# A change to a kernel

A Trainium2 kernel in raw Bass. Each change is traced through the code before it is run; then its result is given, and at the end why.

## The inputs

From the reference program:

~~~python
kernel_name = 'mk_flamingo_gated_d1_seqx_r8_b3ad37'
~~~

The reference program's inputs, by name, type and shape:

~~~text
x: float32 [4, 256, 256]
ctx_1024: float32 [4, 256, 128]
g_xattn: float32 [1]
g_ffn: float32 [1]
L0_xattn_in_proj_w: float32 [256, 128]
L0_xattn_conv_w: float32 [256, 4]
L0_xattn_conv_b: float32 [256]
L0_xattn_x_proj_w: float32 [40, 256]
L0_xattn_dt_proj_w: float32 [256, 8]
L0_xattn_dt_proj_b: float32 [256]
L0_xattn_A_log: float32 [256, 16]
L0_xattn_D: float32 [256]
L0_ffn_gate_w: float32 [8, 256]
L0_ffn_shared_wg: float32 [352, 256]
L0_ffn_shared_wu: float32 [352, 256]
L0_ffn_shared_wd: float32 [256, 352]
L0_ffn_exp_wg: float32 [8, 176, 256]
L0_ffn_exp_wu: float32 [8, 176, 256]
L0_ffn_exp_wd: float32 [8, 256, 176]
~~~

## The kernel

This version passes the check below. Parts that the changes do not touch are left out, as marked.

~~~python
from contextlib import ExitStack
import numpy as np
import concourse.bass as bass
from concourse import mybir
F32 = mybir.dt.float32
BF16 = mybir.dt.bfloat16
U32 = mybir.dt.uint32
ALU = mybir.AluOpType
ACT = mybir.ActivationFunctionType
P = 128
B, L, D = 4, 256, 256
DM, DI, DS, DC, DR = 128, 256, 16, 4, 8
EH = DI // P
LH = L // P
KT = D // P
NE, FF = 8, 176
NU = NE + 2
FCAT = NU * FF
FB = (FCAT + P - 1) // P
LASTF = FCAT - (FB - 1) * P
SCALE = 2.5
EPS = 1e-5
# ... lines 23 to 26 left out
PC_ALOG = PC_D + EH
PC_GX = PC_ALOG + EH * DS
PC_GF = PC_GX + 1
PC_IOTA = PC_GF + 1
NPC = PC_IOTA + NE
# ... lines 32 to 86 stand in the diff
def mixer(nc, ctxT, x, params, w_in, w_x, w_dt, w_gate, w_up, w_down, ident_in, sel_in, out):
    order = schedule()
    with ExitStack() as stack:
        def sb(name, shape, dt=F32):
            return stack.enter_context(nc.sbuf_tensor(name, shape, dt))
        def ps(name, shape, dt=F32):
            return stack.enter_context(nc.psum_tensor(name, shape, dt))
        def sem(name):
            return stack.enter_context(nc.semaphore(name))
        ctx_sb = sb("ctx_sb", [P, B, L])
        x_sb = sb("x_sb", [P, B, LH, D])
        par = sb("par", [P, NPC])
# ... lines 99 to 101 left out
        wg = sb("wg", [P, KT, NE])
        wup = sb("wup", [P, KT, NU, 2 * FF])
        wdn = sb("wdn", [P, FB, D])
        ident = sb("ident", [P, P])
        sel = sb("sel", [P, 2 * DS, P], BF16)
        cwh = sb("cwh", [P, EH * DC + EH])
        aneg = sb("aneg", [P, EH * DS])
        aexp = sb("aexp", [P, EH * DS])
        gtanh = sb("gtanh", [P, 2])
        gates = sb("gates", [P, 2])
        minus_half = sb("minus_half", [P, B * LH])
        zst = sb("zst", [P, B * LH, 6])
        zmv = sb("zmv", [P, B * LH, 2])
        zve = sb("zve", [P, B * LH])
        zrs = sb("zrs", [P, B * LH])
        zn = sb("zn", [P, LH, L])
        zt = sb("zt", [P, LH, L])
        sz = sb("sz", [P, 2, LH, L])
# ... lines 120 to 124 left out
        parts = sb("parts", [XROWS, 2, L], BF16)
# ... lines 126 to 130 left out
        drel = sb("drel", [P, EH, L])
        dy = sb("dy", [P, EH, L])
        dnc = sb("dnc", [P, EH, L])
        dsum = sb("dsum", [P, EH, L])
        delta = sb("delta", [P, 2, EH, L])
# ... lines 136 to 146 stand in the diff
        mv2 = sb("mv2", [P, LH, 2])
        ve2 = sb("ve2", [P, LH])
        rs2 = sb("rs2", [P, LH])
        hn = sb("hn", [P, LH, D])
        hnT = sb("hnT", [P, 2, KT, L])
        rex = sb("rex", [P, LH * NE])
        rs1 = sb("rs1", [P, LH * NE])
        score = sb("score", [P, LH * NE])
        top = sb("top", [P, LH, 8])
        topi = sb("topi", [P, LH, 8], U32)
        topf = sb("topf", [P, LH, 2])
        den = sb("den", [P, LH])
        rden = sb("rden", [P, LH])
        topw = sb("topw", [P, LH, 2])
        pick = sb("pick", [P, LH, 2, NE])
        wtok = sb("wtok", [P, 2, LH, NE])
        tg = sb("tg", [P, 2, FF])
        ag = sb("ag", [P, 2, FF])
        hcat = sb("hcat", [P, 2, FCAT])
# ... lines 166 to 172 stand in the diff
        psD = ps("psD", [P, 2, D])
        d_par, d_ctx0, d_ctx, d_win, d_wx = sem("d_par"), sem("d_ctx0"), sem("d_ctx"), sem("d_win"), sem("d_wx")
        d_wdt, d_id, d_sel, d_x0, d_x = sem("d_wdt"), sem("d_id"), sem("d_sel"), sem("d_x0"), sem("d_x")
        d_wg, d_wup, d_wdn = sem("d_wg"), sem("d_wup"), sem("d_wdn")
# ... lines 177 to 183 stand in the diff
        s_xdbl, s_xd, s_hi, s_rest, s_parts = sem("s_xdbl"), sem("s_xd"), sem("s_hi"), sem("s_rest"), sem("s_parts")
# ... lines 185 to 191 stand in the diff
                                                       sem("s_rex"), sem("s_rt"), sem("s_w"))
        s_up, s_tanh, s_ag, s_mul, s_tr, s_ht, s_dn, s_fin = (sem("s_up"), sem("s_tanh"), sem("s_ag"), sem("s_mul"),
# ... lines 194 to 207 stand in the diff
                return []
            t, j = divmod(u0, NU)
            return [NG * t + g for g in range(NG) if group_last_unit(g) == j]
        block = stack.enter_context(nc.Block())
        @block.sync
        def _(sp):
            sp.dma_start(ctx_sb[:, 0, :], ctxT[:, 0, :]).then_inc(d_ctx0, 16)
            sp.dma_start(wx[:, :, :], w_x).then_inc(d_wx, 16)
            sp.dma_start(sel[0:XROWS, :, :], sel_in).then_inc(d_sel, 16)
            sp.dma_start(x_sb[:, 0], x[0].rearrange("(h p) d -> p h d", p=P)).then_inc(d_x0, 16)
            sp.dma_start(ctx_sb[:, 1:B, :], ctxT[:, 1:B, :]).then_inc(d_ctx, 16)
            for b in range(1, B):
                sp.dma_start(x_sb[:, b], x[b].rearrange("(h p) d -> p h d", p=P)).then_inc(d_x, 16)
            sp.dma_start(wg[:, :, :], w_gate).then_inc(d_wg, 16)
            for k in range(KT):
# ... lines 223 to 225 left out
            for task, i in order:
# ... lines 227 to 229 left out
                elif task == "dt" and i >= 1:
# ... lines 231 to 233 left out
                    sp.dma_start(bb[:, i % 2], brows[i].unsqueeze(0).broadcast_to([P, DS, L])).then_inc(d_bb, 16)
                elif task in ("gate", "flush"):
                    for unit in ([i] if task == "gate" else range(UNITS, UNITS + 4)):
                        for g in groups_after(unit, 4):
                            t, q = divmod(g, NG)
                            if q == NG - 1:
                                b, h = divmod(t, LH)
                                sp.wait_ge(s_fin, t + 1)
                                sp.dma_start(out[b, h * P:(h + 1) * P, :], outb[:, t % 2, :]).then_inc(d_out[t % 2], 16)
            for q in d_out:
                sp.wait_ge(q, 16 * B * LH // 2)
        @block.tensor
        def _(pe):
            psM_read = []
            def take_misc(reader, value):
                if psM_read:
                    pe.wait_ge(*psM_read.pop())
                psM_read.append((reader, value))
            def spread_b(k):
                b = 2 * k // DS
                take_misc(s_bb, k + 1)
                pe.wait_ge(s_parts, b + 1)
                for i in range(2):
                    last = pe.matmul(psM[:, i * L:(i + 1) * L], sel[0:XROWS, (2 * k + i) % DS, :], parts[:, b % 2, :],
                                     start=True, stop=True)
                last.then_inc(s_bps, 1)
            for task, i in order:
                if task == "project":
# ... lines 262 to 267 left out
                    for h in range(EH):
                        last = pe.matmul(psM[:, h * L:(h + 1) * L], win[:, h * P:(h + 1) * P], ctx_sb[:, i, :],
                                         start=True, stop=True)
                    last.then_inc(s_xin, 1)
                elif task == "xproj":
# ... lines 273 to 276 left out
                    for h in range(EH):
                        last = pe.matmul(psM[0:XM, 0:L], wx[:, h, :], u[:, i % 2, h, :], start=(h == 0), stop=(h == EH - 1))
                    last.then_inc(s_xdbl, 1)
                elif task == "dt":
# ... lines 281 to 284 left out
                    for h in range(EH):
                        last = pe.matmul(psM[:, h * L:(h + 1) * L], wdt[XROWS:XM, h * P:(h + 1) * P],
                                         xdbl[XROWS:XM, :], start=True, stop=True)
                    last.then_inc(s_dtp, 1)
                elif task == "spread_b":
                    if i == 0:
# ... lines 291 to 324 stand in the diff
                elif task == "logits":
                    take_misc(s_rex, i + 1)
# ... lines 327 to 335 stand in the diff
                    for unit in ([i] if task == "up" else range(UNITS, UNITS + 4)):
                        if unit < UNITS:
                            t, j = divmod(unit, NU)
# ... lines 339 to 345 stand in the diff
                                last = pe.matmul(psU[:, unit % 2, 0:2 * FF], hnT[:, b % 2, k, lh * P:(lh + 1) * P],
                                                 wup[:, k, j, :], start=(k == 0), stop=(k == KT - 1))
                            last.then_inc(s_up, 1)
                        for g in groups_after(unit, 2):
                            t, q = divmod(g, NG)
                            take_misc(s_ht, g + 1)
                            pe.wait_ge(s_mul, unit - 1)
                            for f in range(*GROUPS[q]):
                                m = P if f < FB - 1 else LASTF
                                c = (f - GROUPS[q][0]) * P
                                last = pe.transpose(psM[0:m, c:c + P], hcat[:, t % 2, f * P:f * P + m], ident[:, :])
                            last.then_inc(s_tr, 1)
                        for g in groups_after(unit, 3):
                            t, q = divmod(g, NG)
# ... lines 360 to 363 left out
                            if q == 0 and t == 0:
                                pe.wait_ge(s_ys, 1)
                            pe.wait_ge(s_ht, g + 1)
                            for f in range(*GROUPS[q]):
                                m = P if f < FB - 1 else LASTF
                                c = (f - GROUPS[q][0]) * P
                                last = pe.matmul(psD[:, 0, :], hT[0:m, g % HT_RING, c:c + P], wdn[0:m, f, :],
                                                 start=(f == 0), stop=(f == FB - 1))
                            last.then_inc(s_dn, 1)
        @block.scalar
        def _(act):
            act.dma_start(par[:, :], params).then_inc(d_par, 16)
            act.dma_start(win[:, :], w_in).then_inc(d_win, 16)
# ... lines 377 to 393 stand in the diff
                act.copy(bb[:, 0, 2 * k:2 * k + 2, :].rearrange("p s l -> p (s l)"), psM[:, :]).then_inc(s_bb, 1)
            for task, i in order:
                if task == "load":
                    act.wait_ge(d_par, 16)
                    act.activation(gtanh[:, :], par[:, PC_GX:PC_GX + 2], ACT.Tanh).then_inc(s_gt, 1)
                    act.activation(aexp[:, :], par[:, PC_ALOG:PC_ALOG + EH * DS], ACT.Exp).then_inc(s_aexp, 1)
                elif task == "project_out":
# ... lines 401 to 405 left out
                    for h in range(EH):
                        act.activation(xh[:, i % 2, h, :], psM[:, h * L:(h + 1) * L], ACT.Identity,
                                       scale=Wh[:, h, DC - 1:DC],
# ... lines 409 to 411 left out
                    act.copy(xraw[:, :, :].rearrange("p h l -> p (h l)"), psM[:, :]).then_inc(s_xh, 1)
# ... lines 413 to 417 left out
                elif task == "xproj_out":
# ... lines 419 to 424 left out
                    act.copy(xdbl[0:XM, :], psM[0:XM, 0:L]).then_inc(s_xd, 1)
                    if i >= 2:
                        act.wait_ge(s_cps, DS * (i - 1))
# ... lines 428 to 430 left out
                    act.copy(parts[:, i % 2, :], xdbl[0:XROWS, :]).then_inc(s_hi, 1)
                elif task == "dt_out":
# ... lines 433 to 435 left out
                    for h in range(EH):
                        act.activation(dabs[:, h, :], psM[:, h * L:(h + 1) * L], ACT.Abs,
                                       bias=par[:, PC_DTB + h:PC_DTB + h + 1]).then_inc(s_soft, 1)
                    for h in range(EH):
                        last = act.activation(drel[:, h, :], psM[:, h * L:(h + 1) * L], ACT.Relu,
                                              bias=par[:, PC_DTB + h:PC_DTB + h + 1])
                        last.then_inc(s_soft, 1)
                elif task == "softplus":
                    act.preload_act_table_set("natural_log_exp_and_others")
                    act.wait_ge(s_soft, 6 * i + 2)
                    act.activation(dexp[:, :, :], dabs[:, :, :], ACT.Exp, scale=-1.0).then_inc(s_soft, 1)
                    act.wait_ge(s_soft, 6 * i + 5)
# ... lines 448 to 454 stand in the diff
                elif task == "spread_b":
                    copy_b(i)
                elif task == "first":
                    exps(0)
                elif task == "scan":
                    if i + 1 < B * DS:
                        exps(i + 1)
                elif task == "z_gate":
                    act.wait_ge(s_zn, LH * (i + 1))
                    if i >= 1:
# ... lines 465 to 479 stand in the diff
                            act.wait_ge(s_up, unit + 1)
                            if unit >= 2:
                                act.wait_ge(s_ag, unit - 1)
                            act.activation(tg[:, unit % 2, :], psU[:, unit % 2, 0:FF], ACT.Tanh,
                                           scale=0.5).then_inc(s_tanh, 1)
                        for g in groups_after(unit, 2):
# ... lines 486 to 489 left out
                            full = sum(1 for f in range(*GROUPS[q]) if f < FB - 1) * P
                            last = act.copy(hT[:, g % HT_RING, 0:full], psM[:, 0:full])
                            if q == NG - 1:
                                last = act.copy(hT[0:LASTF, g % HT_RING, full:full + P], psM[0:LASTF, full:full + P])
                            last.then_inc(s_ht, 1)
        @block.vector
        def _(dve):
            links = [0]
            def link(ins):
                links[0] += 1
                ins.then_inc(s_chain, 1)
                dve.wait_ge(s_chain, links[0])
# ... lines 502 to 507 stand in the diff
                dst = hcat[:, t % 2, j * FF:(j + 1) * FF]
                up = psU[:, unit % 2, FF:2 * FF]
                if j < 2:
# ... lines 511 to 523 stand in the diff
                    dve.wait_ge(s_gt, 1)
                    dve.tensor_scalar(gates[:, :], gtanh[:, :], 0.5, None, ALU.mult).then_inc(s_gates, 1)
                    dve.wait_ge(s_aexp, 1)
                    dve.tensor_scalar(aneg[:, :], aexp[:, :], -1.0, None, ALU.mult).then_inc(s_aneg, 1)
                elif task in ("tap0", "tap1", "tap2"):
# ... lines 529 to 533 left out
                    for h in range(EH):
                        if k >= 1:
                            dve.wait_ge(s_tap, EH * ((DC - 1) * i + k - 1) + h + 1)
                        dve.scalar_tensor_tensor(xh[:, i % 2, h, back:L], xraw[:, h, 0:L - back],
                                                 Wh[:, h, k:k + 1], xh[:, i % 2, h, back:L],
                                                 ALU.mult, ALU.add).then_inc(s_tap, 1)
                elif task == "silu_u":
                    dve.wait_ge(s_tu, i + 1)
                    if i >= 2:
                        dve.wait_ge(s_uD, EH * (i - 1))
                    dve.scalar_tensor_tensor(u[:, i % 2], tu[:, :, :], 1.0, xh[:, i % 2], ALU.add,
                                             ALU.mult).then_inc(s_u, 1)
                elif task == "split":
                    dve.wait_ge(s_hi, i + 1)
                    m1, m2 = 2 * 2 * DS, 2 * DS
                    dve.tensor_tensor(rest1[:, :], xdbl[0:m1, :], parts[0:m1, i % 2, :], ALU.subtract).then_inc(s_rest, 1)
                    dve.wait_ge(s_rest, i + 1)
                    link(dve.tensor_copy(parts[0:m1, i % 2, :], rest1[:, :]))
                    link(dve.tensor_tensor(rest2[:, :], rest1[0:m2, :], parts[0:m2, i % 2, :], ALU.subtract))
                    dve.tensor_copy(parts[0:m2, i % 2, :], rest2[:, :]).then_inc(s_parts, 1)
                elif task == "delta":
                    dve.wait_ge(s_soft, 6 * i + 5)
                    link(dve.tensor_scalar(dy[:, :, :], dexp[:, :, :], 1.0, None, ALU.add))
                    link(dve.scalar_tensor_tensor(dnc[:, :, :], dy[:, :, :], -1.0, dexp[:, :, :], ALU.add, ALU.subtract))
                    link(dve.tensor_tensor(dsum[:, :, :], drel[:, :, :], dnc[:, :, :], ALU.subtract))
                    dve.wait_ge(s_soft, 6 * i + 6)
                    if i >= 2:
                        dve.wait_ge(s_dA, DS * (i - 1))
                        dve.wait_ge(s_dbu, DS * (i - 1))
                    dve.tensor_tensor(delta[:, i % 2], dln[:, :, :], dsum[:, :, :], ALU.add).then_inc(s_delta, 1)
# ... lines 564 to 583 stand in the diff
                    if i == 1:
                        dve.wait_ge(d_x, 16 * (B - 1))
                    for h in range(LH):
                        dve.bn_stats(zst[:, i * LH + h, :], x_sb[:, i, h, :]).then_inc(s_zst, 1)
                    dve.wait_ge(s_zst, LH * (i + 1))
                    for h in range(LH):
                        dve.bn_aggr(zmv[:, i * LH + h, :], zst[:, i * LH + h, :]).then_inc(s_zmv, 1)
                elif task == "z_norm":
# ... lines 592 to 595 left out
                    for h in range(LH):
                        c = i * LH + h
                        dve.tensor_scalar(zn[:, h, :], x_sb[:, i, h, :], zmv[:, c, 0:1], zrs[:, c:c + 1],
                                          ALU.subtract, ALU.mult).then_inc(s_zn, 1)
                elif task == "z_gate":
                    dve.wait_ge(s_zt, i + 1)
# ... lines 602 to 663 stand in the diff
                    for unit in ([i] if task == "gate" else range(UNITS, UNITS + 4)):
                        if unit < UNITS:
                            dve.wait_ge(s_tanh, unit + 1)
                            dve.scalar_tensor_tensor(ag[:, unit % 2, :], tg[:, unit % 2, :], 1.0,
                                                     psU[:, unit % 2, 0:FF], ALU.add, ALU.mult).then_inc(s_ag, 1)
                        for g in groups_after(unit, 4):
                            t, q = divmod(g, NG)
                            if q == NG - 1:
                                b, lh = divmod(t, LH)
                                dve.wait_ge(s_dn, g + 1)
                                if t >= 2:
                                    dve.wait_ge(d_out[t % 2], 16 * (t // 2))
                                dve.scalar_tensor_tensor(outb[:, t % 2, :], psD[:, 0, :], gates[:, 1:2],
                                                         x2[:, b, lh, :], ALU.mult, ALU.add).then_inc(s_fin, 1)
# ... lines 678 to 712 stand in the diff
                        pool.wait_ge(s_mh, 1)
                    c = slice(i * LH, (i + 1) * LH)
                    pool.tensor_scalar(zve[:, c], zmv[:, c, 1], EPS, None, ALU.add).then_inc(s_zve, 1)
# ... lines 716 to 727 stand in the diff
    from concourse.bass_utils import run_bass_kernel_spmd
    a = {k: np.asarray(v) for k, v in inputs.items()}
    def halves(w):
        return w.reshape(w.shape[0], -1, P).transpose(2, 1, 0)
    def channels(w):
        return w.reshape(EH, P, -1).transpose(1, 0, 2).reshape(P, -1)
    params = np.concatenate([
        channels(a["L0_xattn_conv_w"]), channels(a["L0_xattn_conv_b"]), channels(a["L0_xattn_dt_proj_b"]),
        channels(a["L0_xattn_D"]), channels(a["L0_xattn_A_log"]),
        np.broadcast_to(a["g_xattn"].reshape(1, 1), (P, 1)), np.broadcast_to(a["g_ffn"].reshape(1, 1), (P, 1)),
        np.broadcast_to(np.arange(NE, dtype=np.float32), (P, NE))], axis=1)
# ... lines 739 to 742 left out
    rows = np.arange(XROWS) % (2 * DS)
    arrays = {
# ... lines 745 to 751 left out
        "w_up": both.reshape(NU, 2 * FF, KT, P).transpose(3, 2, 0, 1),
        "w_down": np.concatenate([a["L0_ffn_shared_wd"].T, a["L0_ffn_exp_wd"].transpose(0, 2, 1).reshape(NE * FF, D)]),
        "ident": np.eye(P, dtype=np.float32),
        "sel": np.broadcast_to((rows[:, None] == np.arange(2 * DS))[:, :, None], (XROWS, 2 * DS, P)).astype(ml_dtypes.bfloat16),
# ... lines 756 to 758 left out
    args = [nc.dram_tensor(k, v.shape, mybir.dt.from_np(v.dtype), kind="ExternalInput").ap() for k, v in arrays.items()]
    out = nc.dram_tensor("out_0", (B, L, D), F32, kind="ExternalOutput").ap()
    mixer(nc, *args, out)
    return run_bass_kernel_spmd(nc, [arrays], core_ids=[0]).results[0]["out_0"]
~~~

## The check

Each version is built for the chip and then run in the instruction-level simulator with its race detector on. The run must end, and the outputs must be finite and agree with the reference within bounds. A version can fail by a data race, a semaphore race, a deadlock, NaN or inf, wrong values, a read of memory that it has not written, or a refusal by the build. The simulator fills memory that was never written with NaN and refuses most reads of bytes that still belong to an earlier tile.

## Change 1, to the kernel above

~~~diff
--- before.py
+++ after.py
@@ -32,55 +32,79 @@
 XROWS = 3 * 2 * DS
 XM = XROWS + DR
 DA_RING, DBU_RING, PROD_RING, HT_RING = 2, 3, 3, 3
+STEPS = B * DS
+SPLIT = (0, B - 1)
+PARTS = [(b, lo, lo + n) for b in range(B) for n in ([1] if b in SPLIT else [LH]) for lo in range(0, LH, n)]
+W = EH * L
 UNITS = B * LH * NU
-FIRST_UNIT = 6
+FIRST_UNIT = 5
+UNITS_PER_STEP = (1.0, 1.3, 1.3, 1.3, 1.0)
 GROUPS = [(0, 4), (4, 8), (8, 12), (12, FB)]
 NG = len(GROUPS)
 def group_last_unit(g):
     return (min(GROUPS[g][1] * P, FCAT) - 1) // FF
+def part_end(p):
+    b, lo, hi = PARTS[p]
+    return b * DS + hi * DS // LH
+def part_of(m):
+    return next(p for p in range(len(PARTS)) if m < part_end(p))
+def step_range(m):
+    b, n = divmod(m, DS)
+    if b not in SPLIT:
+        return b, n, 1, 0, L
+    half, k = divmod(n, DS // LH)
+    return b, LH * k, LH, half * P, (half + 1) * P
+def expert_schedule():
+    at, room, step = {}, 0.0, 0
+    for unit in range(UNITS):
+        t = unit // NU
+        first = next(part_end(p) for p, (b, lo, hi) in enumerate(PARTS) if t < b * LH + hi) + FIRST_UNIT
+        while step < first or room < 1.0:
+            step += 1
+            room = min(room, 1.0) + UNITS_PER_STEP[min(step // DS, B)]
+        room -= 1.0
+        at.setdefault(step, []).append(unit)
+    return at
 def schedule():
-    steps = B * DS
     before = {3: (["project"], ["project_out"], []), 4: ([], [], ["tap0"]), 5: ([], [], ["tap1"]),
               6: ([], [], ["tap2"]), 7: ([], ["tanh_u"], ["silu_u"]), 8: (["xproj"], ["xproj_out"], []),
               9: (["dt"], ["dt_out"], ["split"]), 10: ([], ["softplus"], []), 11: ([], ["skip"], ["delta"])}
     behind = {1: ([], [], ["gate_y"]), 2: (["to_tokens"], [], ["residual"]), 3: ([], [], ["norm"]),
               4: (["to_features"], ["to_features_out"], []), 5: (["logits"], ["logits_out"], []), 6: ([], [], ["route"])}
-    z = {0: ["z_stats"], 12: ["z_norm"], 14: ["z_gate"]}
     order = [("load", 0)]
     for n in sorted(before):
         order += [(t, 0) for part in before[n] for t in part]
-    order += [("first", 0), ("spread_b", 0)]
-    unit_at = {}
-    for u in range(UNITS):
-        b, j = divmod(u, LH * NU)
-        unit_at.setdefault(DS * (b + 1) + FIRST_UNIT + j * DS // (LH * NU), []).append(u)
-    for s in range(DS * (B + 1) + FIRST_UNIT + DS):
+    order += [("first", 0), ("spread_b", 0), ("spread_b", 1)]
+    unit_at = expert_schedule()
+    for s in range(max(max(unit_at), STEPS + max(behind)) + 1):
         b, n = divmod(s, DS)
         units = unit_at.get(s, [])
         if units:
             order.append(("up", units[0]))
-        if 1 <= s <= steps:
-            order.append(("spread_c", s - 1))
+        if s < STEPS:
+            order.append(("spread_c", s))
         if units:
             order.append(("gate", units[0]))
         fill, read, follow = [], [], []
-        for table, of in ((behind, b - 1), (before, b + 1)):
-            if 0 <= of < B and n in table:
-                for a, part in zip((fill, read, follow), table[n]):
+        for table, of, k in [(behind, p, s - part_end(p)) for p in range(len(PARTS))] + [(before, b + 1, n)]:
+            if k in table and (table is behind or of < B):
+                for a, part in zip((fill, read, follow), table[k]):
                     a += [(t, of) for t in part]
-        if b < B and n in z:
-            follow += [(t, b) for t in z[n]]
+        if b < B:
+            z = {0: "z_stats", 4: "z_norm", 6: "z_gate"} if b in SPLIT else {0: "z_stats", 12: "z_norm", 14: "z_gate"}
+            if n in z:
+                follow.append((z[n], b))
         order += fill
-        if s < steps:
+        if s < STEPS:
             order.append(("scan", s))
         if units:
             order.append(("mul", units[0]))
         order += read
-        if 1 <= s <= steps:
+        if 1 <= s <= STEPS:
             order.append(("prod", s - 1))
         order += follow
-        if s % 2 == 0 and s + 2 < DS:
-            order.append(("spread_b", s // 2 + 1))
+        if 2 <= s + 2 < DS // 2:
+            order.append(("spread_b", s + 2))
         for u in units[1:]:
             order += [("up", u), ("gate", u), ("mul", u)]
     return order + [("flush", UNITS)]
@@ -136,11 +160,12 @@
         du = sb("du", [P, 2, EH, L])
         uD = sb("uD", [P, 2, EH, L])
         bb = sb("bb", [P, 2, DS, L])
-        dbu = sb("dbu", [P, DBU_RING, EH, L])
-        hs = sb("hs", [P, 2, EH, L])
-        prod = sb("prod", [P, PROD_RING, EH, L])
-        acc = sb("acc", [P, 2, EH, L])
-        ysum = sb("ysum", [P, EH, L])
+        dbu = sb("dbu", [P, DBU_RING, W])
+        hs = sb("hs", [P, 2, W])
+        prod = sb("prod", [P, PROD_RING, W])
+        acc = sb("acc", [P, 2, W])
+        carry = sb("carry", [P, DS // LH, LH * EH])
+        ysum = sb("ysum", [P, EH, P])
         yg = sb("yg", [P, EH, L])
         x2 = x_sb
         st2 = sb("st2", [P, LH, 6])
@@ -166,7 +191,7 @@
         hT = sb("hT", [P, HT_RING, 4 * P])
         outb = sb("outb", [P, 2, D])
         brows = nc.dram_tensor("brows", (B, DS, L), F32).ap()
-        psA = ps("psA", [P, DA_RING, EH, L])
+        psA = ps("psA", [P, DA_RING, W])
         psC = ps("psC", [P, 2, 512])
         psM = ps("psM", [P, 512])
         psU = ps("psU", [P, 2, 512])
@@ -177,7 +202,7 @@
         d_brow, d_bb = sem("d_brow"), sem("d_bb")
         d_out = [sem("d_out0"), sem("d_out1")]
         s_half, s_aexp, s_aneg, s_gt, s_gates = sem("s_half"), sem("s_aexp"), sem("s_aneg"), sem("s_gt"), sem("s_gates")
-        s_mh, s_zero = sem("s_mh"), sem("s_zero")
+        s_mh, s_zero, s_odd = sem("s_mh"), sem("s_zero"), sem("s_odd")
         s_zst, s_zmv, s_zve, s_zrs, s_zn, s_zt, s_sz = (sem("s_zst"), sem("s_zmv"), sem("s_zve"), sem("s_zrs"),
                                                        sem("s_zn"), sem("s_zt"), sem("s_sz"))
         s_xin, s_xh, s_tap, s_tu, s_u = sem("s_xin"), sem("s_xh"), sem("s_tap"), sem("s_tu"), sem("s_u")
@@ -185,7 +210,8 @@
         s_dtp, s_soft, s_del, s_delta, s_du, s_uD = (sem("s_dtp"), sem("s_soft"), sem("s_del"), sem("s_delta"),
                                                     sem("s_du"), sem("s_uD"))
         s_bps, s_bb, s_cps, s_dA, s_dbu = sem("s_bps"), sem("s_bb"), sem("s_cps"), sem("s_dA"), sem("s_dbu")
-        s_scan, s_prod, s_add, s_nsum = sem("s_scan"), sem("s_prod"), sem("s_add"), sem("s_nsum")
+        s_scan, s_prod, s_add, s_nsum, s_carry = (sem("s_scan"), sem("s_prod"), sem("s_add"), sem("s_nsum"),
+                                                     sem("s_carry"))
         s_ys, s_yg, s_yT, s_x2, s_st2, s_mv2, s_ve2, s_rs2 = (sem("s_ys"), sem("s_yg"), sem("s_yT"), sem("s_x2"),
                                                              sem("s_st2"), sem("s_mv2"), sem("s_ve2"), sem("s_rs2"))
         s_hn, s_hT2, s_hnT, s_log, s_rex, s_rt, s_w = (sem("s_hn"), sem("s_hT2"), sem("s_hnT"), sem("s_log"),
@@ -194,14 +220,19 @@
                                                              sem("s_tr"), sem("s_ht"), sem("s_dn"), sem("s_fin"))
         s_chain = sem("s_chain")
         Wh = cwh[:, 0:EH * DC].rearrange("p (h k) -> p h k", h=EH)
-        def wide(ap, n):
-            return ap.unsqueeze(1).broadcast_to([ap.shape[0], n, ap.shape[1]])
+        def tile(ap, ns):
+            return ap.rearrange("p (s h l) -> p s h l", s=ns, h=EH)
         def on_pe(m):
-            return m < DS and m % 2 == 1
+            return m < part_end(0)
         def added(m):
-            if on_pe(m):
-                return s_nsum, m // 2 + 1
-            return s_add, (m // 2 + 1 if m < DS else m - DS // 2 + 1)
+            return (s_nsum, m + 1) if on_pe(m) else (s_add, m + 1 - part_end(0))
+        def carried(m):
+            return DS // LH * SPLIT.index(m // DS) + m % (DS // LH) + 1
+        def tiles(p):
+            b, lo, hi = PARTS[p]
+            return b, range(lo, hi), b * LH + hi
+        def sums_before(p):
+            return sum(b in SPLIT for b, lo, hi in PARTS[:p])
         def groups_after(unit, lag):
             u0 = unit - lag
             if u0 < 0 or u0 >= UNITS:
@@ -291,34 +322,38 @@
                         pe.wait_ge(d_sel, 16)
                     spread_b(i)
                 elif task == "spread_c":
-                    b, n = divmod(i, DS)
+                    b, s0, ns, l0, l1 = step_range(i)
                     if i == 0:
                         pe.wait_ge(d_sel, 16)
                     if i % DS == 0:
                         pe.wait_ge(s_parts, b + 1)
                     if i >= 2:
                         pe.wait_ge(s_prod, i - 1)
-                    pe.matmul(psC[:, i % 2, 0:L], sel[0:XROWS, DS + n, :], parts[:, b % 2, :],
-                              start=True, stop=True).then_inc(s_cps, 1)
+                    for j in range(ns):
+                        last = pe.matmul(psC[:, i % 2, j * P:j * P + l1 - l0], sel[0:XROWS, DS + s0 + j, :],
+                                         parts[:, b % 2, l0:l1], start=True, stop=True)
+                    last.then_inc(s_cps, 1)
                 elif task == "prod" and on_pe(i):
-                    if i == 1:
+                    if i == 0:
                         pe.wait_ge(d_id, 16)
                     pe.wait_ge(s_prod, i + 1)
-                    pe.matmul(psD[:, :, :], ident[:, :], prod[:, i % PROD_RING], start=(i == 1),
-                              stop=(i == DS - 1)).then_inc(s_nsum, 1)
+                    for j in range(LH):
+                        last = pe.matmul(psD[:, 0, :], ident[:, :], prod[:, i % PROD_RING, j * EH * P:(j + 1) * EH * P],
+                                         start=(i == 0 and j == 0), stop=(i == part_end(0) - 1 and j == LH - 1))
+                    last.then_inc(s_nsum, 1)
                 elif task == "to_tokens":
                     take_misc(s_x2, i + 1)
                     pe.wait_ge(s_yg, i + 1)
-                    for lh in range(LH):
+                    for lh in tiles(i)[1]:
                         for h in range(EH):
                             last = pe.transpose(psM[:, lh * D + h * P:lh * D + (h + 1) * P],
                                                 yg[:, h, lh * P:(lh + 1) * P], ident[:, :])
                     last.then_inc(s_yT, 1)
                 elif task == "to_features":
                     take_misc(s_hnT, i + 1)
-                    pe.wait_ge(s_hn, LH * (i + 1))
+                    pe.wait_ge(s_hn, tiles(i)[2])
                     for k in range(KT):
-                        for lh in range(LH):
+                        for lh in tiles(i)[1]:
                             last = pe.transpose(psM[:, k * L + lh * P:k * L + (lh + 1) * P],
                                                 hn[:, lh, k * P:(k + 1) * P], ident[:, :])
                     last.then_inc(s_hT2, 1)
@@ -327,9 +362,9 @@
                     if i == 0:
                         pe.wait_ge(d_wg, 16)
                     pe.wait_ge(s_hnT, i + 1)
-                    for lh in range(LH):
+                    for lh in tiles(i)[1]:
                         for k in range(KT):
-                            last = pe.matmul(psM[:, lh * NE:(lh + 1) * NE], hnT[:, i % 2, k, lh * P:(lh + 1) * P],
+                            last = pe.matmul(psM[:, lh * NE:(lh + 1) * NE], hnT[:, tiles(i)[0] % 2, k, lh * P:(lh + 1) * P],
                                              wg[:, k, :], start=(k == 0), stop=(k == KT - 1))
                     last.then_inc(s_log, 1)
                 if task in ("up", "flush"):
@@ -339,7 +374,8 @@
                             b, lh = divmod(t, LH)
                             if unit == 0:
                                 pe.wait_ge(d_wup, 16 * KT)
-                            pe.wait_ge(s_hnT, b + 1)
+                            if j == 0:
+                                pe.wait_ge(s_hnT, 1 + next(p for p in range(len(PARTS)) if t < tiles(p)[2]))
                             if unit >= 2:
                                 pe.wait_ge(s_mul, unit - 1)
                             for k in range(KT):
@@ -377,17 +413,21 @@
             act.dma_start(wdt[XROWS:XM, :], w_dt).then_inc(d_wdt, 16)
             act.dma_start(ident[:, :], ident_in).then_inc(d_id, 16)
             def exps(m):
-                b, n = divmod(m, DS)
-                if n == 0:
+                b, s0, ns, l0, l1 = step_range(m)
+                first = 0 if b in SPLIT else 1
+                if m % DS == 0:
                     act.wait_ge(s_delta, b + 1)
                 if m == 0:
                     act.wait_ge(s_aneg, 1)
-                    act.wait_ge(s_zero, 1)
+                if first and m < DS + DA_RING:
+                    act.wait_ge(s_zero, m - DS + 1)
                 if m >= DA_RING:
                     act.wait_ge(s_scan, m - DA_RING + 1)
-                for h in range(EH):
-                    last = act.activation(psA[:, m % DA_RING, h, 1:L], delta[:, b % 2, h, 1:L], ACT.Exp,
-                                          scale=aneg[:, h * DS + n:h * DS + n + 1])
+                dst = tile(psA[:, m % DA_RING], ns)
+                for j in range(ns):
+                    for h in range(EH):
+                        last = act.activation(dst[:, j, h, first:], delta[:, b % 2, h, l0 + first:l1], ACT.Exp,
+                                              scale=aneg[:, h * DS + s0 + j:h * DS + s0 + j + 1])
                 last.then_inc(s_dA, 1)
             def copy_b(k):
                 act.wait_ge(s_bps, k + 1)
@@ -448,7 +488,9 @@
                     act.activation(dln[:, :, :], dexp[:, :, :], ACT.Ln, bias=1.0).then_inc(s_soft, 1)
                 elif task == "skip":
                     if i >= 2:
-                        act.wait_ge(*added(DS * (i - 2)))
+                        act.wait_ge(*added(DS * (i - 2) + (part_end(0) if i - 2 in SPLIT else 0)))
+                    if i == 2:
+                        act.wait_ge(s_yg, 1)
                     for h in range(EH):
                         act.activation(uD[:, i % 2, h, :], u[:, i % 2, h, :], ACT.Copy,
                                        scale=par[:, PC_D + h:PC_D + h + 1]).then_inc(s_uD, 1)
@@ -465,15 +507,18 @@
                         act.wait_ge(s_sz, i)
                     act.activation(zt[:, :, :], zn[:, :, :], ACT.Tanh, scale=0.5).then_inc(s_zt, 1)
                 elif task == "to_features_out":
+                    b, lhs, _ = tiles(i)
                     act.wait_ge(s_hT2, i + 1)
-                    if i >= 2:
-                        act.wait_ge(s_up, LH * NU * (i - 1))
-                    act.copy(hnT[:, i % 2, :, :].rearrange("p k l -> p (k l)"), psM[:, :]).then_inc(s_hnT, 1)
+                    if b >= 2:
+                        act.wait_ge(s_up, LH * NU * (b - 1))
+                    c = slice(lhs[0] * P, (lhs[-1] + 1) * P)
+                    act.copy(hnT[:, b % 2, :, c], psM.rearrange("p (k l) -> p k l", k=KT)[:, :, c]).then_inc(s_hnT, 1)
                 elif task == "logits_out":
                     act.wait_ge(s_log, i + 1)
                     if i >= 1:
                         act.wait_ge(s_w, i)
-                    act.activation(rex[:, :], psM[:, 0:LH * NE], ACT.Exp, scale=-1.0).then_inc(s_rex, 1)
+                    c = slice(tiles(i)[1][0] * NE, (tiles(i)[1][-1] + 1) * NE)
+                    act.activation(rex[:, c], psM[:, c], ACT.Exp, scale=-1.0).then_inc(s_rex, 1)
                 if task in ("up", "flush"):
                     for unit in ([i] if task == "up" else range(UNITS, UNITS + 4)):
                         if unit < UNITS:
@@ -502,6 +547,7 @@
             def mul(unit):
                 t, j = divmod(unit, NU)
                 b, lh = divmod(t, LH)
+                part = next(p for p in range(len(PARTS)) if t < tiles(p)[2])
                 if j == 0 and t >= 2:
                     dve.wait_ge(s_tr, NG * (t - 1))
                 dve.wait_ge(s_ag, unit + 1)
@@ -511,13 +557,12 @@
                     last = dve.tensor_tensor(dst, ag[:, unit % 2, :], up, ALU.mult)
                 else:
                     if j == 2:
-                        dve.wait_ge(s_w, b + 1)
+                        dve.wait_ge(s_w, part + 1)
                     last = dve.scalar_tensor_tensor(dst, up, wtok[:, b % 2, lh, j - 2:j - 1], ag[:, unit % 2, :],
                                                     ALU.mult, ALU.mult)
                 last.then_inc(s_mul, 1)
             for task, i in order:
                 if task == "load":
-                    dve.memset(psA[:, :, :, 0:1], 0.0).then_inc(s_zero, 1)
                     dve.memset(minus_half[:, :], -0.5).then_inc(s_mh, 1)
                     dve.wait_ge(d_par, 16)
                     dve.tensor_scalar(cwh[:, :], par[:, PC_CONVW:PC_DTB], 0.5, None, ALU.mult).then_inc(s_half, 1)
@@ -564,20 +609,39 @@
                     dve.wait_ge(s_delta, i + 1)
                     dve.tensor_tensor(du[:, i % 2], delta[:, i % 2], u[:, i % 2], ALU.mult).then_inc(s_du, 1)
                 elif task == "scan":
+                    b, s0, ns, l0, l1 = step_range(i)
                     dve.wait_ge(s_dA, i + 1)
                     dve.wait_ge(s_dbu, i + 1)
                     if i >= 2:
                         dve.wait_ge(s_prod, i - 1)
-                    flat = "p h l -> p (h l)"
-                    dve.tensor_tensor_scan(hs[:, i % 2].rearrange(flat), psA[:, i % DA_RING].rearrange(flat),
-                                           dbu[:, i % DBU_RING].rearrange(flat), 0.0, ALU.mult, ALU.add).then_inc(s_scan, 1)
+                    if ns == 1:
+                        dve.tensor_tensor_scan(hs[:, i % 2], psA[:, i % DA_RING], dbu[:, i % DBU_RING], 0.0,
+                                               ALU.mult, ALU.add).then_inc(s_scan, 1)
+                    else:
+                        if l0:
+                            dve.wait_ge(s_carry, carried(i))
+                        for c in range(LH * EH):
+                            r = slice(c * P, (c + 1) * P)
+                            start = carry[:, s0 // LH, c:c + 1] if l0 else 0.0
+                            last = dve.tensor_tensor_scan(hs[:, i % 2, r], psA[:, i % DA_RING, r],
+                                                          dbu[:, i % DBU_RING, r], start, ALU.mult, ALU.add)
+                        last.then_inc(s_scan, 1)
+                        if b == 0 and i >= DS - DA_RING:
+                            dve.wait_ge(s_scan, i + 1)
+                            dve.memset(psA[:, i % DA_RING].rearrange("p (h l) -> p h l", h=EH)[:, :, 0:1],
+                                       0.0).then_inc(s_zero, 1)
                 elif task == "prod":
+                    b, s0, ns, l0, l1 = step_range(i)
                     dve.wait_ge(s_scan, i + 1)
+                    if ns > 1 and l0 == 0:
+                        dve.tensor_copy(carry[:, s0 // LH, :],
+                                        hs[:, i % 2].rearrange("p (c l) -> p c l", l=P)[:, :, P - 1]).then_inc(s_carry, 1)
                     dve.wait_ge(s_cps, i + 1)
                     if i >= PROD_RING:
                         dve.wait_ge(*added(i - PROD_RING))
-                    dve.tensor_tensor(prod[:, i % PROD_RING], hs[:, i % 2], wide(psC[:, i % 2, 0:L], EH),
-                                      ALU.mult).then_inc(s_prod, 1)
+                    c = psC[:, i % 2, 0:ns * (l1 - l0)].rearrange("p (s l) -> p s l", s=ns)
+                    dve.tensor_tensor(tile(prod[:, i % PROD_RING], ns), tile(hs[:, i % 2], ns),
+                                      c.unsqueeze(2).broadcast_to([P, ns, EH, l1 - l0]), ALU.mult).then_inc(s_prod, 1)
                 elif task == "z_stats":
                     if i == 0:
                         dve.wait_ge(d_x0, 16)
@@ -602,62 +666,73 @@
                     dve.scalar_tensor_tensor(sz[:, i % 2], zt[:, :, :], 1.0, zn[:, :, :], ALU.add,
                                              ALU.mult).then_inc(s_sz, 1)
                 elif task == "gate_y":
-                    dve.wait_ge(s_sz, i + 1)
-                    if i >= 1:
-                        dve.wait_ge(s_yT, i)
-                    if i == 0:
-                        dve.wait_ge(s_nsum, DS // 2)
-                        dve.wait_ge(*added(DS - 2))
-                        dve.tensor_tensor(ysum[:, :, :], psD[:, :, :], acc[:, 0], ALU.add).then_inc(s_ys, 1)
-                        dve.wait_ge(s_ys, 1)
+                    b, lhs, _ = tiles(i)
+                    l0, l1 = lhs[0] * P, (lhs[-1] + 1) * P
+                    dve.wait_ge(*added(part_end(i) - 1))
+                    if b in SPLIT:
+                        if i == 0:
+                            dve.wait_ge(s_uD, EH)
+                            a0, a1 = psD[:, 0, :].rearrange("p (h l) -> p h l", h=EH), uD[:, 0, :, l0:l1]
+                        else:
+                            a0, a1 = (tile(acc[:, i % 2], LH)[:, j] for j in range(LH))
+                        dve.tensor_tensor(ysum[:, :, :], a0, a1, ALU.add).then_inc(s_ys, 1)
+                        dve.wait_ge(s_ys, sums_before(i) + 1)
                         y = ysum[:, :, :]
                     else:
-                        dve.wait_ge(*added(DS * (i + 1) - 1))
-                        y = acc[:, i % 2]
-                    dve.tensor_tensor(yg[:, :, :], y, sz[:, i % 2], ALU.mult).then_inc(s_yg, 1)
+                        y = tile(acc[:, i % 2], 1)[:, 0]
+                    dve.wait_ge(s_sz, b + 1)
+                    if i >= 1:
+                        dve.wait_ge(s_yT, i)
+                    dve.tensor_tensor(yg[:, :, l0:l1], y, sz[:, b % 2, :, l0:l1], ALU.mult).then_inc(s_yg, 1)
                 elif task == "residual":
+                    b, lhs, done = tiles(i)
+                    r = slice(lhs[0], lhs[-1] + 1)
                     dve.wait_ge(s_yT, i + 1)
                     if i == 0:
                         dve.wait_ge(s_gates, 1)
-                    dve.scalar_tensor_tensor(x2[:, i].rearrange("p h d -> p (h d)"), psM[:, :], gates[:, 0:1],
-                                             x_sb[:, i].rearrange("p h d -> p (h d)"), ALU.mult, ALU.add).then_inc(s_x2, 1)
+                    dve.scalar_tensor_tensor(x2[:, b, r], psM.rearrange("p (h d) -> p h d", h=LH)[:, r], gates[:, 0:1],
+                                             x_sb[:, b, r], ALU.mult, ALU.add).then_inc(s_x2, 1)
                     dve.wait_ge(s_x2, i + 1)
-                    for h in range(LH):
-                        dve.bn_stats(st2[:, h, :], x2[:, i, h, :]).then_inc(s_st2, 1)
-                    dve.wait_ge(s_st2, LH * (i + 1))
+                    for h in lhs:
+                        dve.bn_stats(st2[:, h, :], x2[:, b, h, :]).then_inc(s_st2, 1)
+                    dve.wait_ge(s_st2, done)
                     if i >= 1:
                         dve.wait_ge(s_rs2, i)
-                    for h in range(LH):
+                    for h in lhs:
                         dve.bn_aggr(mv2[:, h, :], st2[:, h, :]).then_inc(s_mv2, 1)
                 elif task == "norm":
+                    b, lhs, done = tiles(i)
                     dve.wait_ge(s_rs2, i + 1)
-                    dve.wait_ge(s_mv2, LH * (i + 1))
+                    dve.wait_ge(s_mv2, done)
                     if i >= 1:
                         dve.wait_ge(s_hT2, i)
-                    for h in range(LH):
-                        dve.tensor_scalar(hn[:, h, :], x2[:, i, h, :], mv2[:, h, 0:1], rs2[:, h:h + 1],
+                    for h in lhs:
+                        dve.tensor_scalar(hn[:, h, :], x2[:, b, h, :], mv2[:, h, 0:1], rs2[:, h:h + 1],
                                           ALU.subtract, ALU.mult).then_inc(s_hn, 1)
                 elif task == "route":
+                    b, lhs, _ = tiles(i)
+                    r = slice(lhs[0], lhs[-1] + 1)
+                    c = slice(lhs[0] * NE, (lhs[-1] + 1) * NE)
                     dve.wait_ge(s_rex, i + 1)
-                    link(dve.tensor_scalar(rs1[:, :], rex[:, :], 1.0, None, ALU.add))
-                    link(dve.reciprocal(score[:, :], rs1[:, :]))
-                    for h in range(LH):
+                    link(dve.tensor_scalar(rs1[:, c], rex[:, c], 1.0, None, ALU.add))
+                    link(dve.reciprocal(score[:, c], rs1[:, c]))
+                    for h in lhs:
                         last = dve.max(top[:, h, :], score[:, h * NE:(h + 1) * NE])
                     link(last)
-                    for h in range(LH):
+                    for h in lhs:
                         last = dve.max_index(topi[:, h, :], top[:, h, :], score[:, h * NE:(h + 1) * NE])
                     link(last)
-                    dve.tensor_copy(topf[:, :, :], topi[:, :, 0:2])
-                    link(dve.scalar_tensor_tensor(den[:, :], top[:, :, 0], 1e-20, top[:, :, 1], ALU.add, ALU.add))
-                    link(dve.reciprocal(rden[:, :], den[:, :]))
-                    link(dve.scalar_tensor_tensor(topw[:, :, :], top[:, :, 0:2], SCALE,
-                                                  rden[:, :].unsqueeze(2).broadcast_to([P, LH, 2]), ALU.mult, ALU.mult))
-                    for h in range(LH):
-                        for r in range(2):
-                            last = dve.tensor_scalar(pick[:, h, r, :], par[:, PC_IOTA:PC_IOTA + NE], topf[:, h, r:r + 1],
-                                                     topw[:, h, r:r + 1], ALU.is_equal, ALU.mult)
+                    dve.tensor_copy(topf[:, r, :], topi[:, r, 0:2])
+                    link(dve.scalar_tensor_tensor(den[:, r], top[:, r, 0], 1e-20, top[:, r, 1], ALU.add, ALU.add))
+                    link(dve.reciprocal(rden[:, r], den[:, r]))
+                    link(dve.scalar_tensor_tensor(topw[:, r, :], top[:, r, 0:2], SCALE,
+                                                  rden[:, r].unsqueeze(2).broadcast_to([P, len(lhs), 2]), ALU.mult, ALU.mult))
+                    for h in lhs:
+                        for k in range(2):
+                            last = dve.tensor_scalar(pick[:, h, k, :], par[:, PC_IOTA:PC_IOTA + NE], topf[:, h, k:k + 1],
+                                                     topw[:, h, k:k + 1], ALU.is_equal, ALU.mult)
                     link(last)
-                    dve.tensor_tensor(wtok[:, i % 2], pick[:, :, 0, :], pick[:, :, 1, :], ALU.add).then_inc(s_w, 1)
+                    dve.tensor_tensor(wtok[:, b % 2, r], pick[:, r, 0, :], pick[:, r, 1, :], ALU.add).then_inc(s_w, 1)
                 elif task == "mul":
                     mul(i)
                 if task in ("gate", "flush"):
@@ -678,35 +753,44 @@
         @block.gpsimd
         def _(pool):
             def times_b(m):
-                b, n = divmod(m, DS)
-                if n == 0:
+                b, s0, ns, l0, l1 = step_range(m)
+                if m % DS == 0:
                     pool.wait_ge(s_du, b + 1)
-                if b == 0 and n % 2 == 0:
-                    pool.wait_ge(s_bb, n // 2 + 1)
-                if b >= 1 and n == 0:
+                if m < DS // LH:
+                    pool.wait_ge(s_bb, m + 1)
+                if b >= 1 and m % DS == 0:
                     pool.wait_ge(d_bb, 16 * b)
                 if m >= DBU_RING:
                     pool.wait_ge(s_scan, m - DBU_RING + 1)
-                pool.tensor_tensor(dbu[:, m % DBU_RING], du[:, b % 2], wide(bb[:, b % 2, n, :], EH),
+                shape = [P, ns, EH, l1 - l0]
+                pool.tensor_tensor(tile(dbu[:, m % DBU_RING], ns),
+                                   du[:, b % 2, :, l0:l1].unsqueeze(1).broadcast_to(shape),
+                                   bb[:, b % 2, s0:s0 + ns, l0:l1].unsqueeze(2).broadcast_to(shape),
                                    ALU.mult).then_inc(s_dbu, 1)
             for task, i in order:
                 if task == "spread_b" and i == 0:
                     times_b(0)
                 elif task == "scan":
-                    if i + 1 < B * DS:
+                    if i + 1 < STEPS:
                         times_b(i + 1)
                 elif task == "prod" and not on_pe(i):
-                    b, n = divmod(i, DS)
+                    b, s0, ns, l0, l1 = step_range(i)
+                    p = part_of(i)
+                    dst, new = tile(acc[:, p % 2], ns), tile(prod[:, i % PROD_RING], ns)
                     pool.wait_ge(s_prod, i + 1)
-                    if n == 0:
+                    if s0 == 0:
                         pool.wait_ge(s_uD, EH * (b + 1))
-                        if b >= 2:
-                            pool.wait_ge(s_yg, b - 1)
-                        before = uD[:, b % 2]
+                        if p >= 2:
+                            pool.wait_ge(s_yg, p - 1)
+                        if ns > 1:
+                            pool.tensor_copy(dst[:, 1], new[:, 1]).then_inc(s_odd, 1)
+                        last = pool.tensor_tensor(dst[:, 0], uD[:, b % 2, :, l0:l1], new[:, 0], ALU.add)
                     else:
-                        pool.wait_ge(*added(i - 2 if b == 0 else i - 1))
-                        before = acc[:, b % 2]
-                    pool.tensor_tensor(acc[:, b % 2], before, prod[:, i % PROD_RING], ALU.add).then_inc(s_add, 1)
+                        pool.wait_ge(*added(i - 1))
+                        if ns > 1:
+                            pool.wait_ge(s_odd, sums_before(p))
+                        last = pool.tensor_tensor(acc[:, p % 2], acc[:, p % 2], prod[:, i % PROD_RING], ALU.add)
+                    last.then_inc(s_add, 1)
                 elif task == "z_stats":
                     pool.wait_ge(s_zmv, LH * (i + 1))
                     if i == 0:
@@ -716,12 +800,14 @@
                     pool.wait_ge(s_zve, i + 1)
                     pool.tensor_tensor(zrs[:, c], zve[:, c], minus_half[:, c], ALU.pow).then_inc(s_zrs, 1)
                 elif task == "residual":
-                    pool.wait_ge(s_mv2, LH * (i + 1))
-                    if i >= 1:
-                        pool.wait_ge(s_hn, LH * i)
-                    pool.tensor_scalar(ve2[:, :], mv2[:, :, 1], EPS, None, ALU.add).then_inc(s_ve2, 1)
+                    b, lhs, done = tiles(i)
+                    r = slice(lhs[0], lhs[-1] + 1)
+                    pool.wait_ge(s_mv2, done)
+                    if i >= 1:
+                        pool.wait_ge(s_hn, tiles(i - 1)[2])
+                    pool.tensor_scalar(ve2[:, r], mv2[:, r, 1], EPS, None, ALU.add).then_inc(s_ve2, 1)
                     pool.wait_ge(s_ve2, i + 1)
-                    pool.tensor_tensor(rs2[:, :], ve2[:, :], minus_half[:, 0:LH], ALU.pow).then_inc(s_rs2, 1)
+                    pool.tensor_tensor(rs2[:, r], ve2[:, r], minus_half[:, 0:len(lhs)], ALU.pow).then_inc(s_rs2, 1)
 def kernel(**inputs):
     import concourse.bacc as bacc
     import ml_dtypes
~~~

### Trace

1. The hunks in order.
 - Constants: `PARTS`, `SPLIT`, `W`, `FIRST_UNIT` 6 to 5, `UNITS_PER_STEP`, helper functions, `expert_schedule`, `schedule`. `spread_c` moves one step earlier, `behind` is keyed by part, and z tasks move for batches 0 and 3.
 - SBUF: `dbu`, `hs`, `prod`, `acc` become flat, `carry` is new, `ysum` is halved. PSUM: `psA` is flat.
 - Semaphores: `s_odd`, `s_carry` are new. `added`, `carried`, `tiles`, `sums_before` set the counts.
 - PE: `psC` by two states, `psD` sum for steps 0..7, per-part transposes and logits, and the `s_hnT` wait at j == 0.
 - ACT: `exps` by tiles with `s_zero`; `uD` waits, `hnT` and `rex` slices.
 - DVE: `mul` waits `part + 1`; four-piece scans, `carry` copy, `psA` column memset, `gate_y`, `residual`, `norm`, `route` slices.
 - Pool: `times_b`, `acc` sums with an odd half, `ve2`/`rs2` slices.

2. Parts. `PARTS` = (0,0,1), (0,1,2), (1,0,2), (2,0,2), (3,0,1), (3,1,2), with `part_end` 8, 16, 32, 48, 56, 64. `step_range(0)` gives s0=0, ns=2, l 0:128; `step_range(8)` gives s0=0, l 128:256; `step_range(15)` gives s0=14. `step_range(20)` gives n=4, ns=1, l 0:256. Every state and column is covered once.

3. Is `psA` column 0 zero for batches 1 and 2? `exps(0..15)` uses first=0 and writes whole tiles. Scans 14 and 15 are followed by `dve.wait_ge(s_scan, i + 1)` and the memset of slots 0 and 1, giving `s_zero` 1 and 2. `exps(16)` waits 1 and `exps(17)` waits 2, so each ACT write to the bank follows its memset. Scan 16 waits `s_dA` 17, behind that chain. In batch 3, first=0 again. The flattened scan resets at h=1 through the zero column.

4. Does the carry hold the right value? Prod 0..7 copies column 127 of four tiles, and `s_carry` reaches 8. Scan 8 waits `carried(8)` = 1, scan 15 waits 8. Scan 56 waits 8+0+1 = 9, produced by prod 48. The order c = s*EH+h matches the four scan ranges. The copy reads `hs` before scan i+2 rewrites it: that scan waits `s_prod >= i+1`, which prod i raises behind the copy on the same FIFO engine, as the Trainium skill's TensorE page describes VectorE. Counts hold.

5. B and C terms. `spread_b(k)` writes states 2k, 2k+1; `times_b(m)` for m < 8 waits `s_bb >= m+1`. `spread_b` 0 and 1 precede the loop and 2..7 follow at s = 0..5, so `times_b(2)` at scan 1 finds its producer issued at the end of s=0. `spread_c(s)` waits `s_prod >= s-1`, which frees slot s%2. Two start=True matmuls in one `psC` bank use disjoint columns and do not accumulate, so clearing `has_written` bits loses nothing (the Trainium skill's PSUM page: bits are cleared, not data).

6. The sums. Steps 0..7 accumulate both states into `psD[:, 0, :]`, with start only at i=0, j=0; `added(7)` = (`s_nsum`, 8). Part 1: i=8 writes `dst[:,1]` by copy (`s_odd` 1) and `dst[:,0]` from `uD`; i=9 waits `s_add` 1 and `s_odd` `sums_before(1)` = 1. Part 4 gives 2, part 5 gives 3, matching the increments. `s_ys` waits are 1, 2, 3, 4 for parts 0, 1, 4, 5. `acc` reuse at part 2 waits `s_yg` 1, at part 5 waits 4. These hold.

7. `x2 = x_sb` is overwritten in place. Is z read first? Batch 0: `z_norm` at s=4, `residual(0)` at s=10. Batch 3: `z_norm` at 52, `residual(4)` at 58. Both run on DVE in that order.

8. Misc bank order. Fills at k = 2, 4, 5 after part ends 8 or 0 mod 16 land on n = 10, 12, 13 or 2, 4, 5, while `before` fills use 3, 8, 9. No two fills meet in a step with a reader behind both.

9. Where do units land against `route`? Run `expert_schedule` by hand. For unit 0: t=0, part 0, first = 8 + 5 = 13. At step 1, room = 0+1 = 1; at step 2, room = 1+1 = 2; afterwards `min(room, 1.0) + 1.0` stays 2 up to step 13. The loop leaves at step 13 and room becomes 1.0, so at[13] = [0].
 Unit 1: step is 13, and room 1.0 is not below 1.0, so it also takes 13 and room is 0.
 Unit 2: room 0 < 1.0, so step 14, room 1.0, at[14] = [2].

10. Is the routing weight ready on DVE at step 14? Unit 2 has t=0, j=2, and `mul(2)` runs `dve.wait_ge(s_w, part + 1)` with part 0, so it needs `s_w >= 1`. The only increment is the last line of `route`, `...then_inc(s_w, 1)`. `route` of part 0 is `behind[6]`, third list, hence in `follow` at s = 8 + 6 = 14. In that step `schedule` emits up 2, spread_c 14, gate 2, scan 14, then `("mul", units[0])`, the read list, prod 13, and only then `order += follow`. DVE therefore meets `mul(2)` before `route(0)` in its own instruction stream, and blocks on a semaphore that only its own later instruction raises.

11. Could another route raise `s_w`? No: `route(0)` is the earliest, and none appears before s=14. The old schedule started at k=6 with units 0 and 1 there (j*16//20 = 0) and unit 2 at k=7, after `route`. Lowering the start to k=5 while letting idle room bring two units into the first step, then one at k=6, puts j=2 ahead of `route`. The `gate` wait on `s_tanh` does not alter this order.

12. Other consequences: `logits_out` for part 0 is already issued at s=13, so its data is not what is missing. The block is purely the DVE program order. ACT then stops for want of `s_scan`, PE for `s_prod` or `s_mul`, and SP never sees `s_fin`.

13. Weighing. The part, carry, zero-column and sum counts close. `psM.rearrange` on the tensor itself is the one form whose acceptance is less directly shown, though the tensor interface uses the same spelling. The DVE self-wait at step 14 is certain on every schedule, and nothing traced before it fails. The forecast is a hang.

Verdict before the run: it deadlocks (chance of passing: 3 in 100).

### Result

The version deadlocked.

~~~text
DeadlockException: Deadlock detected!
simulate(): machine quiescent with 18 timeline(s) still parked — deadlock:
  Core 0: DVE waits for an instruction of its own.
  Core 0: DVE is stuck at I-2100 (TensorScalarPtr, kernel.py:561): s_w (Sem172) is 0 and must be >= 1. DVE I-2124 (TensorTensor, kernel.py:735) would add 1, but comes 13 instructions after this wait, on the same engine; 5 more instructions would add to it.
  Core 0: ACT is stuck at I-1206 (EventSemaphore, just before kernel.py:528): s_up (Sem173) is 4 and must be >= 5. PE I-258 (Matmult, kernel.py:382) would add 1, but comes 3 instructions after I-254, where PE is stuck; 75 more instructions would add to it.
  Core 0: PL is stuck at I-3311 (EventSemaphore, just before kernel.py:792): s_prod (Sem154) is 13 and must be >= 14. DVE I-2104 (TensorTensor, kernel.py:643) would add 1, but comes 2 instructions after I-2100, where DVE is stuck; 50 more instructions would add to it.
  Core 0: PE is stuck at I-254 (Matmult, kernel.py:333): s_prod (Sem154) is 13 and must be >= 14. DVE I-2104 (TensorTensor, kernel.py:643
~~~

## Why change 1 failed

Another version passed the same check. Against the failing version:

~~~diff
--- before.py
+++ after.py
@@ -59,9 +59,11 @@
     for unit in range(UNITS):
         t = unit // NU
         first = next(part_end(p) for p, (b, lo, hi) in enumerate(PARTS) if t < b * LH + hi) + FIRST_UNIT
+        if unit % NU >= 2:
+            first += 2
         while step < first or room < 1.0:
             step += 1
-            room = min(room, 1.0) + UNITS_PER_STEP[min(step // DS, B)]
+            room = min(room, 0.99) + UNITS_PER_STEP[min(step // DS, B)]
         room -= 1.0
         at.setdefault(step, []).append(unit)
     return at
~~~

DVE waits for work later in its own stream. `expert_schedule` has `first` = 8 + `FIRST_UNIT` = 13 for tile 0. Idle steps hold `room` at 2, so units 0 and 1 both land on step 13. Unit 2 then lands on step 14. Being `j == 2`, it is the first unit whose `mul` runs `dve.wait_ge(s_w, part + 1)`, here `s_w >= 1`. The only increment is the last line of `route`. `route` of part 0 also belongs to step 14 (8 + 6), but in `follow`, which `schedule` appends after `("mul", units[0])`. The message agrees: I-2124 would add the 1, but comes 13 instructions after I-2100. ACT, Pool and PE are parked downstream of this.

In the passing version, `first += 2` for `unit % NU >= 2` gives step 15 or later, after `route`. The rule holds for every part: end + 7 against end + 6. The 0.99 cap alone would also move unit 2 to 15, by putting unit 1 on 14 (not run). This cures the ordering; it does not silence a check.

A chip would hang too (not run): the TensorE and PSUM pages call VectorE's queue strict FIFO, and the hang guide lists unsatisfiable semaphore waits as a cause. The deciding order comes from the code, and the message confirms it.

The trace in hindsight. The forecast was right, and by the real cause. Steps 9 and 10 decided it: unit 2 on step 14, and `mul` ahead of `follow`. Step 12 is false in "ACT then stops for want of `s_scan`". Scan 14 precedes the blocked `mul`, so `s_scan` reaches 15, the count that `exps(16)` waits for; its `s_zero` and `s_delta` counts are met by then too. ACT is stuck on `s_up`, 4 against 5, for unit 4. The same step's "PE for `s_prod` or `s_mul`" resolves to `s_prod`, 13 against 14, which fits `spread_c` 15. The open doubt about `psM.rearrange` is settled as far as the simulator: the build accepted it and the repaired version, which leaves it unchanged, passed the check.

To carry over. When a change retimes tasks in a shared static schedule, compute the first step of each consumer and its producer on the same engine. If the steps are equal, check their order within the step, including units bunched by credit saved up while idle.
